# A change to a kernel

A Trainium2 kernel in Tile for eight cores. Each change is traced through the code before it is run; then its result is given, and at the end why.

## The inputs

From the reference program:

~~~python
kernel_name = 'mk_xattn_ffn_d1_seqx_r8_d9a661'
~~~

The reference program's inputs, by name, type and shape, before any split over the cores:

~~~text
x: bfloat16 [2, 512, 128]
ctx_1024: bfloat16 [2, 32, 128]
L0_xattn_Wq: bfloat16 [128, 128]
L0_xattn_Wk: bfloat16 [128, 128]
L0_xattn_Wv: bfloat16 [128, 128]
L0_xattn_Wo: bfloat16 [128, 128]
L0_xattn_bo: bfloat16 [128]
L0_ffn_centroids: bfloat16 [8, 128]
L0_ffn_gamma: bfloat16 [8, 128]
L0_ffn_beta: bfloat16 [8, 128]
L0_ffn_W1: bfloat16 [8, 512, 128]
L0_ffn_b1: bfloat16 [8, 512]
L0_ffn_W2: bfloat16 [8, 128, 512]
L0_ffn_b2: bfloat16 [8, 128]
~~~

## The kernel

This version passes the check below.

~~~python
import numpy as np
import ml_dtypes
from concourse import mybir
import concourse.bass as bass
BF = mybir.dt.bfloat16
F32 = mybir.dt.float32
U32 = mybir.dt.uint32
AF = mybir.ActivationFunctionType
ALU = mybir.AluOpType
AX = mybir.AxisListType
EPS = 1e-5
SCALE = float(np.float32(1.0) / np.sqrt(np.float32(8.0)))
NEG = -1e30
def input_shard_spec():
    return {
        "x": ("core_a", ("core_b", "hbm"), None),
        "ctx_1024": ("core_a", None, None),
    }
def kernel(tc, ins, outs):
    nc = tc.nc
    with tc.tile_pool(name="sb", bufs=1) as sb, \
         tc.tile_pool(name="wk", bufs=3) as wk, \
         tc.tile_pool(name="ps", bufs=1, space=bass.MemoryType.PSUM) as ps:
        with tc.manual_schedule():
            _body(tc, nc, ins, outs[0], sb, wk, ps)
def _body(tc, nc, ins, out, sb, wk, ps):
    def T(shape, dt=BF, name=None):
        return sb.tile(shape, dt, name=name)
    def tp(shape, dt=BF, name=None):
        return ps.tile(shape, dt, name=name, tag="t", bufs=2)
    def hp(shape, dt=F32, name=None):
        return ps.tile(shape, dt, name=name, tag="h", bufs=3)
    V, A, P, PE = nc.vector, nc.scalar, nc.gpsimd, nc.tensor
    ones = T([128, 128], name="ones")
    V.memset(ones[:], 1.0)
    ctx = T([128, 128], name="ctx")
    V.memset(ctx[:], 0.0)
    sm = T([128, 128], name="sm")
    V.memset(sm[:], 0.0)
    zer = T([128, 128], name="zer")
    V.memset(zer[:], 0.0)
    b2p = T([128, 128], name="b2p")
    V.memset(b2p[:], 0.0)
    b1p = T([128, 512], name="b1p")
    V.memset(b1p[:], 0.0)
    b2q = T([128, 128], name="b2q")
    V.memset(b2q[:], 0.0)
    aug = T([128, 128], name="aug")
    V.memset(aug[:], 0.0)
    V.memset(aug[:, 0:1], 1.0)
    IC = T([128, 265], name="IC")
    V.memset(IC[:, 264:265], -1.0 / 128)
    cst = T([128, 3], F32, name="cst")
    V.memset(cst[:, 0:1], EPS)
    V.memset(cst[:, 1:2], float(np.log(SCALE)))
    V.memset(cst[:, 2:3], EPS * EPS)
    iota = T([128, 8], F32, name="iota")
    for e in range(8):
        V.memset(iota[:, e:e + 1], float(e))
    b1x = T([128, 3, 512], name="b1x")
    V.memset(b1x[:], 0.0)
    for i in range(3):
        V.memset(b1x[32 * i + 32:32 * i + 33, i, :], NEG)
    wq_n = T([128, 128], name="wq_n")
    nc.sync.dma_start(out=wq_n[:], in_=ins["L0_xattn_Wq"][:])
    wk_n = T([128, 128], name="wk_n")
    A.dma_start(out=wk_n[:], in_=ins["L0_xattn_Wk"][:])
    A.preload_act_table_set("natural_log_exp_and_others")
    xs = T([128, 128], name="xs")
    nc.sync.dma_start(out=xs[:], in_=ins["x"][0])
    pidt = T([128, 1], U32, name="pidt")
    nc.sync.dma_start(out=pidt[:], in_=nc.partition_id_tensor[:].broadcast_to([128, 1]))
    wv_n = T([128, 128], name="wv_n")
    nc.sync.dma_start(out=wv_n[:], in_=ins["L0_xattn_Wv"][:])
    nc.sync.dma_start(out=sm[0:8], in_=ins["L0_ffn_centroids"][:])
    nc.sync.dma_start(out=sm[8:16], in_=ins["L0_ffn_gamma"][:])
    nc.sync.dma_start(out=sm[16:24], in_=ins["L0_ffn_beta"][:])
    nc.sync.dma_start(out=sm[24:25], in_=ins["L0_xattn_bo"][:].unsqueeze(0))
    w1T = []
    for i in range(4):
        w = T([128, 1024], name=f"w1T{i}")
        nc.sync.dma_start_transpose(
            out=w[:].unsqueeze(1), in_=ins["L0_ffn_W1"][2 * i:2 * i + 2].rearrange("e f d -> (e f) d"))
        w1T.append(w)
    w2T = []
    for i in range(2):
        w = T([128, 4, 512], name=f"w2T{i}")
        nc.sync.dma_start_transpose(
            out=w[:], in_=ins["L0_ffn_W2"][4 * i:4 * i + 4].rearrange("e d f -> (e d) f"))
        w2T.append(w)
    P.dma_start(out=ctx[0:32], in_=ins["ctx_1024"][0])
    ident = T([128, 128], name="ident")
    P.affine_select(out=ident[:], in_=ones[:], pattern=[[-1, 128]], base=0, channel_multiplier=1,
                    compare_op=ALU.is_equal, fill=0.0)
    wo_n = T([128, 128], name="wo_n")
    P.dma_start(out=wo_n[:], in_=ins["L0_xattn_Wo"][:])
    kmg = T([128, 2, 8], name="kmg")
    P.affine_select(out=kmg[:], in_=ones[:, 0:16].rearrange("p (g h) -> p g h", h=8),
                    pattern=[[-64, 2], [-8, 8]], base=0, channel_multiplier=1,
                    compare_op=ALU.is_ge, fill=0.0)
    P.affine_select(out=kmg[:], in_=kmg[:], pattern=[[64, 2], [8, 8]], base=7, channel_multiplier=-1,
                    compare_op=ALU.is_ge, fill=0.0)
    R = T([128, 256], name="R")
    P.affine_select(out=R[:].rearrange("p (h k) -> p h k", k=32),
                    in_=ones[:, 0:32].unsqueeze(1).broadcast_to([128, 8, 32]),
                    pattern=[[0, 8], [-1, 32]], base=0, channel_multiplier=1,
                    compare_op=ALU.is_equal, fill=0.0)
    M0 = T([128, 128], name="M0")
    P.affine_select(out=M0[:], in_=zer[:], pattern=[[1, 128]], base=0, channel_multiplier=-1,
                    compare_op=ALU.is_ge, fill=NEG)
    bm = T([128, 4, 8], name="bm")
    P.affine_select(out=bm[:], in_=ones[:, 0:32].rearrange("p (g h) -> p g h", h=8),
                    pattern=[[-32, 4], [0, 8]], base=0, channel_multiplier=1,
                    compare_op=ALU.is_ge, fill=0.0)
    P.affine_select(out=bm[:], in_=bm[:], pattern=[[32, 4], [0, 8]], base=31, channel_multiplier=-1,
                    compare_op=ALU.is_ge, fill=0.0)
    bmf = bm[:].rearrange("p g e -> p (g e)")
    P.tensor_copy(IC[:, 0:128], ident[:])
    P.tensor_scalar_add(IC[:, 128:256], ident[:], -1.0 / 128)
    P.dma_start(out=b2p[0:5], in_=ins["L0_ffn_b2"][0:5])
    P.dma_start(out=b1p[0:5], in_=ins["L0_ffn_b1"][0:5])
    sel = T([128, 5, 128], name="sel")
    P.affine_select(out=sel[:], in_=ones[:].unsqueeze(1).broadcast_to([128, 5, 128]),
                    pattern=[[-1, 5], [0, 128]], base=0, channel_multiplier=1,
                    compare_op=ALU.is_equal, fill=0.0)
    P.dma_start(out=b1x[0:1], in_=ins["L0_ffn_b1"][5:8].unsqueeze(0))
    P.dma_start(out=b2q[33:98:32], in_=ins["L0_ffn_b2"][5:8])
    dum = ps.tile([128, 128], F32, name="dum", tag="y", bufs=2)
    def warm(n):
        for _ in range(n):
            PE.matmul(dum[:], lhsT=ones[:], rhs=ones[:], start=True, stop=True)
    warm(21)
    pk = tp([128, 256], name="pk")
    PE.transpose(pk[:, 0:128], wk_n[:], ident[:])
    wsum = T([128, 1], F32, name="wsum")
    V.reduce_sum(wsum[:], wq_n[:], axis=AX.X)
    wqc = T([128, 128], name="wqc")
    V.scalar_tensor_tensor(wqc[:], wsum[:].broadcast_to([128, 128]), -1.0 / 128, wq_n[:], op0=ALU.mult, op1=ALU.add)
    kmr = T([128, 8], F32, name="kmr")
    V.tensor_reduce(kmr[:], kmg[:].rearrange("p g h -> p h g"), axis=AX.X, op=ALU.add)
    pq = tp([128, 128], BF, name="pq")
    PE.transpose(pq[:], wqc[:], ident[:])
    pc = hp([128, 128], BF, name="pc")
    PE.transpose(pc[:], ctx[:], ident[:])
    px = hp([128, 128], BF, name="px")
    PE.transpose(px[:], xs[:], ident[:])
    wkT = T([128, 128], name="wkT")
    A.copy(wkT[:], pk[:, 0:128])
    ctxT = T([128, 4, 32], name="ctxT")
    A.copy(ctxT[:], pc[:, 0:32].unsqueeze(1).broadcast_to([128, 4, 32]))
    wqT = T([128, 128], name="wqT")
    V.tensor_copy(wqT[:], pq[:])
    pa = T([128, 1], U32, name="pa")
    V.tensor_scalar(pa[:], pidt[:], 3, None, op0=ALU.bitwise_and)
    xT = T([128, 128], name="xT")
    V.tensor_copy(xT[:], px[:])
    msk = T([128, 128], name="msk")
    V.scalar_tensor_tensor(msk[:], pa[:].broadcast_to([128, 128]), 0.0, M0[:], op0=ALU.is_equal, op1=ALU.mult)
    warm(3)
    pkt = hp([128, 32], name="pkt")
    PE.matmul(pkt[:], lhsT=wkT[:], rhs=ctxT[:, 0, :], start=True, stop=True)
    pqt = tp([128, 128], F32, name="pqt")
    PE.matmul(pqt[:], lhsT=wqT[:], rhs=xT[:], start=True, stop=True)
    warm(1)
    kbd = T([128, 8, 32], name="kbd")
    V.tensor_tensor(
        kbd[:], pkt[:].unsqueeze(1).broadcast_to([128, 8, 32]),
        kmr[:].unsqueeze(2).broadcast_to([128, 8, 32]), op=ALU.mult)
    kbdf = kbd[:].rearrange("p h k -> p (h k)")
    qT = T([128, 128], name="qT")
    A.copy(qT[:], pqt[:])
    st = T([128, 6], F32, name="st")
    mv = T([128, 2], F32, name="mv")
    V.bn_stats(st[:], xs[:])
    V.bn_aggr(mv[:], st[:])
    lv = T([128, 1], F32, name="lv")
    A.activation(lv[:], mv[:, 1:2], AF.Ln, bias=cst[:, 0:1])
    rs = T([128, 1], F32, name="rs")
    A.activation(rs[:], lv[:], AF.Exp, scale=-0.5, bias=cst[:, 1:2])
    sc = [hp([128, 256], name=f"sc{j}") for j in range(2)]
    for j in range(2):
        PE.matmul(sc[j][:], lhsT=msk[:], rhs=R[:], start=True, stop=False, skip_group_check=True)
    for j in range(2):
        r = slice(64 * j, 64 * j + 64)
        PE.matmul(sc[j][:], lhsT=qT[r, :], rhs=kbdf[r, :], start=False, stop=True, skip_group_check=True)
    psm = tp([128, 128], BF, name="psm")
    PE.transpose(psm[:], sm[:], ident[:])
    pv = tp([128, 128], name="pv")
    PE.transpose(pv[:], wv_n[:], ident[:])
    A.copy(IC[:, 256:264], psm[:, 0:8])
    wvT = T([128, 128], name="wvT")
    A.copy(wvT[:], pv[:])
    boB = T([128, 128], name="boB")
    A.copy(boB[:], psm[:, 24:25].broadcast_to([128, 128]))
    gT = T([128, 16], F32, name="gT")
    A.copy(gT[:], psm[:, 8:24])
    warm(4)
    nm = T([128, 16], F32, name="nm")
    sd = T([128, 16, 32], F32, name="sd")
    pr = T([128, 16, 32], name="pr")
    for j in range(2):
        V.tensor_reduce(nm[:, 8 * j:8 * j + 8], sc[j][:].rearrange("p (h k) -> p h k", k=32), axis=AX.X, op=ALU.max)
    for j in range(2):
        V.tensor_tensor(sd[:, 8 * j:8 * j + 8, :], sc[j][:].rearrange("p (h k) -> p h k", k=32),
                        nm[:, 8 * j:8 * j + 8].unsqueeze(2).broadcast_to([128, 8, 32]), op=ALU.subtract)
    pvr = tp([128, 4, 32], F32, name="pvr")
    PE.matmul(pvr[:], lhsT=ctxT[:].rearrange("p a b -> p (a b)"), rhs=wvT[:], start=True, stop=True)
    vx = T([128, 4, 32], name="vx")
    V.tensor_tensor(vx[:], pvr[:], bmf.unsqueeze(1).broadcast_to([128, 4, 32]), op=ALU.mult)
    pwo = tp([128, 265], F32, name="pwo")
    PE.matmul(pwo[:], lhsT=wo_n[:], rhs=IC[:], start=True, stop=True)
    for j in range(2):
        A.activation(pr[:, 8 * j:8 * j + 8, :], sd[:, 8 * j:8 * j + 8, :], AF.Exp, scale=rs[:])
    warm(8)
    prf = pr[:].rearrange("p h k -> p (h k)")
    pT = T([128, 4, 128], name="pT")
    den = T([128, 16], F32, name="den")
    pps = []
    def ptr(g, pp):
        PE.transpose(pp, prf[:, g * 128:(g + 1) * 128], ident[:])
    pp0 = hp([128, 2, 128], BF, name="pp0")
    ptr(0, pp0[:, 0, :])
    ptr(1, pp0[:, 1, :])
    V.reduce_sum(den[:, 0:8], pr[:, 0:8, :], axis=AX.X)
    x2 = ps.tile([128, 256], F32, name="x2", tag="x2")
    PE.matmul(x2[:], lhsT=xT[:], rhs=IC[:, 0:256], start=True, stop=False)
    PE.matmul(x2[:], lhsT=boB[:], rhs=IC[:, 0:256], start=False, stop=False)
    pc8 = tp([128, 8], F32, name="pc8")
    PE.matmul(pc8[:], lhsT=ones[:], rhs=IC[:, 256:264], start=True, stop=True)
    V.reduce_sum(den[:, 8:16], pr[:, 8:16, :], axis=AX.X)
    pp2 = hp([128, 128], BF, name="pp2")
    ptr(2, pp2[:])
    pp3 = hp([128, 128], BF, name="pp3")
    ptr(3, pp3[:])
    A.copy(pT[:, 0:2, :], pp0[:])
    pT2 = T([128, 128], name="pT2")
    V.tensor_copy(pT2[:], pp2[:])
    pT3 = T([128, 128], name="pT3")
    A.copy(pT3[:], pp3[:])
    rec = T([128, 16], F32, name="rec")
    V.reciprocal(rec[:], den[:])
    WW = T([128, 265], name="WW")
    A.copy(WW[:], pwo[:])
    csum = T([128, 8], F32, name="csum")
    A.copy(csum[:], pc8[:])
    warm(3)
    yn = T([128, 128], name="yn")
    def attn_out(i, lhs):
        py = tp([128, 2, 32], F32, name=f"py{i}")
        for g in range(2):
            PE.matmul(py[:, g, :], lhsT=lhs[g], rhs=vx[:, 2 * i + g, :], start=True, stop=True)
        V.tensor_tensor(
            yn[:, 64 * i:64 * i + 64].rearrange("p (h e) -> p h e", e=8),
            py[:].rearrange("p g (h e) -> p (g h) e", e=8),
            rec[:, 8 * i:8 * i + 8].unsqueeze(2).broadcast_to([128, 8, 8]), op=ALU.mult)
    attn_out(0, [pT[:, 0, :], pT[:, 1, :]])
    attn_out(1, [pT2[:], pT3[:]])
    xr = hp([128, 9], F32, name="xr")
    PE.matmul(xr[:], lhsT=xT[:], rhs=IC[:, 256:265], start=True, stop=False)
    PE.matmul(xr[:], lhsT=boB[:], rhs=IC[:, 256:265], start=False, stop=False)
    ys = [ps.tile([128, 3, 128], F32, name=f"y{j}", tag="y", bufs=2) for j in range(2)]
    def yslot(e):
        return ys[e % 2][:, e // 2, :]
    def yinit(e):
        PE.matmul(yslot(e), lhsT=sel[:, e, :], rhs=b2p[:], start=(e < 2), stop=False, skip_group_check=True)
    for e in range(3):
        yinit(e)
    pyt = tp([128, 128], name="pyt")
    PE.transpose(pyt[:], yn[:], ident[:])
    yT = T([128, 128], name="yT")
    V.tensor_copy(yT[:], pyt[:])
    for e in range(3, 5):
        yinit(e)
    PE.matmul(x2[:], lhsT=yT[:], rhs=WW[:, 0:256], start=False, stop=True)
    PE.matmul(xr[:], lhsT=yT[:], rhs=WW[:, 256:265], start=False, stop=True)
    hs = {}
    def bias(e):
        h = hp([128, 4, 128], name=f"h{e}") if e % 5 < 3 else tp([128, 4, 128], F32, name=f"h{e}")
        hs[e] = h
        for c in range(4):
            PE.matmul(h[:, c, :], lhsT=b1p[:, c * 128:(c + 1) * 128], rhs=sel[:, e, :],
                      start=(c == 0), stop=False, skip_group_check=True)
    sq = T([128, 128], name="sq")
    ss = T([128, 1], F32, name="ss")
    A.activation(sq[:], x2[:, 128:256], AF.Square, accum_out=ss[:])
    lv2 = T([128, 2], F32, name="lv2")
    r2 = T([128, 2], F32, name="r2")
    A.activation(lv2[:, 1:2], ss[:], AF.Ln, scale=(1.0 + EPS) / 128, bias=cst[:, 2:3])
    A.activation(r2[:, 1:2], lv2[:, 1:2], AF.Exp, scale=-0.5)
    z = T([128, 128], name="z")
    A.activation(z[:], x2[:, 128:256], AF.Copy, scale=r2[:, 1:2])
    A.activation(lv2[:, 0:1], ss[:], AF.Ln, scale=1.0 / 128, bias=cst[:, 0:1])
    A.activation(r2[:, 0:1], lv2[:, 0:1], AF.Exp, scale=-0.5)
    nmu = T([128, 1], F32, name="nmu")
    V.tensor_copy(nmu[:], xr[:, 8:9])
    S = T([128, 8], F32, name="S")
    V.scalar_tensor_tensor(S[:], csum[:], nmu[:], xr[:, 0:8], op0=ALU.mult, op1=ALU.add)
    mx = T([128, 8], F32, name="mx")
    V.max(mx[:], S[:])
    ix = T([128, 8], U32, name="ix")
    V.max_index(ix[:], mx[:], S[:])
    ixf = T([128, 1], F32, name="ixf")
    V.tensor_copy(ixf[:], ix[:, 0:1])
    V.tensor_scalar(aug[:, 32:128:32], iota[:, 5:8], ixf[:], None, op0=ALU.not_equal)
    V.tensor_scalar(aug[:, 33:128:32], iota[:, 5:8], ixf[:], None, op0=ALU.is_equal)
    for e in range(2):
        bias(e)
    dum2 = tp([128, 128], F32, name="dum2")
    for _ in range(6):
        PE.matmul(dum2[:], lhsT=ones[:], rhs=ones[:], start=True, stop=True)
    bias(2)
    pz = tp([128, 128], name="pz")
    PE.transpose(pz[:], z[:], ident[:])
    pau = tp([128, 128], name="pau")
    PE.transpose(pau[:], aug[:], ident[:])
    zT = T([128, 128], name="zT")
    zTe = {e: T([128, 128], name=f"zT{e}") for e in range(8)}
    def affine(e, eng, src):
        eng.tensor_scalar(zTe[e][:], src, gT[:, e:e + 1], gT[:, 8 + e:9 + e], op0=ALU.mult, op1=ALU.add)
    affine(0, V, pz[:])
    V.tensor_copy(zT[:], pz[:])
    affine(1, V, zT[:])
    affine(2, V, zT[:])
    bias(3)
    augT = T([128, 128], name="augT")
    V.tensor_copy(augT[:], pau[:])
    for e in range(3, 8):
        affine(e, P, zT[:])
    us = T([128, 1], F32, name="us")
    V.tensor_scalar(us[:], mx[:, 0:1], r2[:, 0:1], -80.0, op0=ALU.mult, op1=ALU.max)
    ue = T([128, 1], F32, name="ue")
    al = T([128, 1], F32, name="al")
    gate = T([128, 5], F32, name="gate")
    xk = T([128, 128], F32, name="xk")
    A.copy(xk[:], x2[:, 0:128])
    acc = T([128, 128], F32, name="acc")
    res = T([128, 128], name="res")
    def relu(eng, dst, src):
        if eng is A:
            A.activation(dst, src, AF.Relu)
        else:
            V.tensor_scalar_max(dst, src, 0.0)
    def up(e):
        h = hs[e]
        for c in range(4):
            o = (e % 2) * 512 + c * 128
            PE.matmul(h[:, c, :], lhsT=w1T[e // 2][:, o:o + 128], rhs=zTe[e][:], start=False, stop=(c == 3),
                      skip_group_check=True)
        a = wk.tile([128, 4, 128], BF, name=f"a{e}", tag="a", bufs=5)
        relu(V if e == 5 else A, a[:], h[:])
        return [a[:, c, :] for c in range(4)]
    def biasm(e):
        h = hp([128, 4, 128], name=f"h{e}")
        hs[e] = h
        for c in range(4):
            PE.matmul(h[:, c, :], lhsT=b1x[:, e - 5, c * 128:(c + 1) * 128], rhs=augT[:],
                      start=(c == 0), stop=False, skip_group_check=True)
    def down(e, a):
        dst = yslot(e) if e < 5 else ym[:]
        for c in range(4):
            PE.matmul(dst, lhsT=a[c], rhs=w2T[e // 4][:, c, (e % 4) * 128:(e % 4 + 1) * 128],
                      start=False, stop=(c == 3 and e not in (5, 6)), skip_group_check=True)
    aa = {}
    aa[0] = up(0)
    A.activation(ue[:], us[:], AF.Exp, scale=-1.0)
    aa[1] = up(1)
    bias(4)
    aa[2] = up(2)
    V.scalar_tensor_tensor(acc[:], x2[:, 128:256], r2[:, 0:1], xk[:], op0=ALU.mult, op1=ALU.add)
    V.tensor_scalar_add(ue[:], ue[:], 1.0)
    aa[3] = up(3)
    V.reciprocal(al[:], ue[:])
    V.tensor_scalar(gate[:], iota[:, 0:5], ixf[:], al[:], op0=ALU.is_equal, op1=ALU.mult)
    ym = ps.tile([128, 128], F32, name="ym", tag="x2")
    for e in range(8):
        down(e, aa[e])
        if e < 5:
            V.scalar_tensor_tensor(acc[:], yslot(e), gate[:, e:e + 1], acc[:], op0=ALU.mult, op1=ALU.add)
        if e + 5 < 8:
            biasm(e + 5)
        if e + 4 < 8:
            aa[e + 4] = up(e + 4)
        if e == 3:
            PE.matmul(ym[:], lhsT=augT[:], rhs=b2q[:], start=True, stop=False, skip_group_check=True)
    V.scalar_tensor_tensor(res[:], ym[:], al[:], acc[:], op0=ALU.mult, op1=ALU.add)
    every = T([128, 8, 128], name="every")
    with tc.collective(replica_groups=[list(range(8))], shared_outs=[every[:]], sems=1) as cc:
        (recv,) = cc.sems
        cc.remote_dma_broadcast_einops(every[:], res[:], remote_sem=recv, repeat="R p f -> S p R f")
        cc.wait_inc(recv, 16, acquire=[every[:]])
    nc.sync.dma_start(out=out.rearrange("b (r p) f -> p (b r) f", p=128), in_=every[:])
~~~

## The check

Each version is built for the chip and then run in the instruction-level simulator with its race detector on. The run must end, and the outputs must be finite and agree with the reference within bounds. A version can fail by a data race, a semaphore race, a deadlock, NaN or inf, wrong values, a read of memory that it has not written, or a refusal by the build. The simulator fills memory that was never written with NaN and refuses most reads of bytes that still belong to an earlier tile. Tile gives a tile its slot at its first write; tiles of one tag take their slots in the order in which the code first writes them, while other ready work may be reordered; a deadlock over slots is found when the kernel is built.

## Change 1, to the kernel above

~~~diff
--- before.py
+++ after.py
@@ -58,9 +58,6 @@
     for e in range(8):
         V.memset(iota[:, e:e + 1], float(e))
     b1x = T([128, 3, 512], name="b1x")
-    V.memset(b1x[:], 0.0)
-    for i in range(3):
-        V.memset(b1x[32 * i + 32:32 * i + 33, i, :], NEG)
     wq_n = T([128, 128], name="wq_n")
     nc.sync.dma_start(out=wq_n[:], in_=ins["L0_xattn_Wq"][:])
     wk_n = T([128, 128], name="wk_n")
@@ -123,6 +120,9 @@
     P.affine_select(out=sel[:], in_=ones[:].unsqueeze(1).broadcast_to([128, 5, 128]),
                     pattern=[[-1, 5], [0, 128]], base=0, channel_multiplier=1,
                     compare_op=ALU.is_equal, fill=0.0)
+    P.memset(b1x[:], 0.0)
+    for i in range(3):
+        P.memset(b1x[32 * i + 32:32 * i + 33, i, :], NEG)
     P.dma_start(out=b1x[0:1], in_=ins["L0_ffn_b1"][5:8].unsqueeze(0))
     P.dma_start(out=b2q[33:98:32], in_=ins["L0_ffn_b2"][5:8])
     dum = ps.tile([128, 128], F32, name="dum", tag="y", bufs=2)
@@ -255,9 +255,12 @@
             rec[:, 8 * i:8 * i + 8].unsqueeze(2).broadcast_to([128, 8, 8]), op=ALU.mult)
     attn_out(0, [pT[:, 0, :], pT[:, 1, :]])
     attn_out(1, [pT2[:], pT3[:]])
-    xr = hp([128, 9], F32, name="xr")
-    PE.matmul(xr[:], lhsT=xT[:], rhs=IC[:, 256:265], start=True, stop=False)
-    PE.matmul(xr[:], lhsT=boB[:], rhs=IC[:, 256:265], start=False, stop=False)
+    xrz = tp([128, 320], F32, name="xrz")
+    xr = xrz[:, 0:9]
+    pz = xrz[:, 128:192].bitcast(BF)
+    pau = xrz[:, 256:320].bitcast(BF)
+    PE.matmul(xr, lhsT=xT[:], rhs=IC[:, 256:265], start=True, stop=False)
+    PE.matmul(xr, lhsT=boB[:], rhs=IC[:, 256:265], start=False, stop=False)
     ys = [ps.tile([128, 3, 128], F32, name=f"y{j}", tag="y", bufs=2) for j in range(2)]
     def yslot(e):
         return ys[e % 2][:, e // 2, :]
@@ -272,7 +275,7 @@
     for e in range(3, 5):
         yinit(e)
     PE.matmul(x2[:], lhsT=yT[:], rhs=WW[:, 0:256], start=False, stop=True)
-    PE.matmul(xr[:], lhsT=yT[:], rhs=WW[:, 256:265], start=False, stop=True)
+    PE.matmul(xr, lhsT=yT[:], rhs=WW[:, 256:265], start=False, stop=True)
     hs = {}
     def bias(e):
         h = hp([128, 4, 128], name=f"h{e}") if e % 5 < 3 else tp([128, 4, 128], F32, name=f"h{e}")
@@ -292,9 +295,9 @@
     A.activation(lv2[:, 0:1], ss[:], AF.Ln, scale=1.0 / 128, bias=cst[:, 0:1])
     A.activation(r2[:, 0:1], lv2[:, 0:1], AF.Exp, scale=-0.5)
     nmu = T([128, 1], F32, name="nmu")
-    V.tensor_copy(nmu[:], xr[:, 8:9])
+    V.tensor_copy(nmu[:], xrz[:, 8:9])
     S = T([128, 8], F32, name="S")
-    V.scalar_tensor_tensor(S[:], csum[:], nmu[:], xr[:, 0:8], op0=ALU.mult, op1=ALU.add)
+    V.scalar_tensor_tensor(S[:], csum[:], nmu[:], xrz[:, 0:8], op0=ALU.mult, op1=ALU.add)
     mx = T([128, 8], F32, name="mx")
     V.max(mx[:], S[:])
     ix = T([128, 8], U32, name="ix")
@@ -303,27 +306,19 @@
     V.tensor_copy(ixf[:], ix[:, 0:1])
     V.tensor_scalar(aug[:, 32:128:32], iota[:, 5:8], ixf[:], None, op0=ALU.not_equal)
     V.tensor_scalar(aug[:, 33:128:32], iota[:, 5:8], ixf[:], None, op0=ALU.is_equal)
-    for e in range(2):
+    for e in range(4):
         bias(e)
-    dum2 = tp([128, 128], F32, name="dum2")
-    for _ in range(6):
-        PE.matmul(dum2[:], lhsT=ones[:], rhs=ones[:], start=True, stop=True)
-    bias(2)
-    pz = tp([128, 128], name="pz")
-    PE.transpose(pz[:], z[:], ident[:])
-    pau = tp([128, 128], name="pau")
-    PE.transpose(pau[:], aug[:], ident[:])
+    PE.transpose(pz, z[:], ident[:])
     zT = T([128, 128], name="zT")
     zTe = {e: T([128, 128], name=f"zT{e}") for e in range(8)}
     def affine(e, eng, src):
         eng.tensor_scalar(zTe[e][:], src, gT[:, e:e + 1], gT[:, 8 + e:9 + e], op0=ALU.mult, op1=ALU.add)
-    affine(0, V, pz[:])
-    V.tensor_copy(zT[:], pz[:])
+    affine(0, V, pz)
+    V.tensor_copy(zT[:], pz)
     affine(1, V, zT[:])
     affine(2, V, zT[:])
-    bias(3)
     augT = T([128, 128], name="augT")
-    V.tensor_copy(augT[:], pau[:])
+    V.tensor_copy(augT[:], pau)
     for e in range(3, 8):
         affine(e, P, zT[:])
     us = T([128, 1], F32, name="us")
@@ -363,9 +358,10 @@
     aa = {}
     aa[0] = up(0)
     A.activation(ue[:], us[:], AF.Exp, scale=-1.0)
+    PE.transpose(pau, aug[:], ident[:])
     aa[1] = up(1)
+    aa[2] = up(2)
     bias(4)
-    aa[2] = up(2)
     V.scalar_tensor_tensor(acc[:], x2[:, 128:256], r2[:, 0:1], xk[:], op0=ALU.mult, op1=ALU.add)
     V.tensor_scalar_add(ue[:], ue[:], 1.0)
     aa[3] = up(3)
~~~

### Trace

1. The diff, hunk by hunk.
 - b1x setup: four `V.memset` lines removed from the top.
 - `P.memset` versions of them added before the b1x and b2q DMAs on the Pool queue.
 - xr: the `hp` tile (tag "h") becomes `xrz = tp([128, 320], F32)`, tag "t". Views: xr columns 0:9, pz 128:192 as BF, pau 256:320 as BF.
 - The last xr matmul and two Vector reads use the new names.
 - `bias` runs for e = 0..3 together; dum2 and the separate pz and pau tiles go; the pau transpose leaves this place; the affines and the augT copy read the views.
 - In the up phase, `PE.transpose(pau, aug[:], ident[:])` appears after `up(0)`, and `bias(4)` moves behind `up(2)`.

2. b1x. The tile is [128, 3, 512] BF, in SBUF, so Pool may write it. `P.memset(b1x[:], 0.0)` comes first, then rows 32, 64 and 96 get NEG for i = 0, 1, 2, then `P.dma_start(out=b1x[0:1], ...)` fills row 0. Does anything read b1x in between? The only readers are the matmuls in `biasm(5)` to `biasm(7)`, later in the code. The memsets overlap as writes on Pool, and the Trainium skill (GPSIMD engine) warns that consecutive Pool instructions are no barrier between cores. Here a partition is served by the same core in both memsets, and the DMA's overlap is an access that Tile tracks and orders. Closed.

3. Size and legality of xrz. 320 x 4 = 1280 bytes fit a 2048-byte bank. xr takes bytes 0..35, pz 512..767, pau 1024..1279. 64 fp32 words bitcast to 128 bf16, the width of a transpose. Unit step, even count and a 4-byte start mean each element lands where its view says.

4. Does a transpose disturb xr's accumulation? The Trainium skill (PSUM) says a 2-byte transpose clears the bank's written-bits and overwrites only its words. The xr group is three matmuls: `start=True`, a middle one, then `lhsT=yT ... stop=True`. The pz transpose is later on the same engine queue, when xr is complete; xr's data stays. Closed by the order of the PE lines.

5. Could PE and Vector collide in the shared bank? `nmu` and `S` are read from xrz before the pz transpose in the code; pz is then read by `affine(0, V, pz)` and `tensor_copy(zT[:], pz)`. Accesses by two engines to one bank of one tile are serialised by Tile. No bank conflict follows.

6. Slots of tag "t", bufs=2. Order of first writes: pk, pq, pqt, psm, pv, pvr, pwo, pc8, py0, py1, xrz, pyt, h3, h4. pwo's slot passes to py0 and then to xrz, and pc8's slot to py1 and then to pyt. h3 takes pyt's slot once `V.tensor_copy(yT[:], pyt[:])` is done, ahead of `bias(3)`. h4 needs xrz's slot, so every xrz access must finish; the last in code order is the pau transpose after `up(0)`, on PE ahead of `bias(4)`. No wait points backwards. No cycle.

7. Slots of tag "h", bufs=3. After pp0, pp2 and pp3 come h0, h1, h2, then h5, h6, h7. With xr out of this tag, h0 needs pp0 back, whose reader is `A.copy(pT[:, 0:2, :], pp0[:])`. h5 in trip e=0 needs h0, released by the relu in `up(0)`; h6 in trip 1 needs h1, h7 in trip 2 needs h2. The relus are already issued in each case. Closed.

8. Moved `bias(4)`. h4 is read by `up(4)` in trip e=0, after `bias(4)`. The writer precedes its reader.

9. Who writes pau before its first read? The read is `V.tensor_copy(augT[:], pau)`, directly after the bias and affine lines and before `for e in range(3, 8): affine(e, P, zT[:])`. The only write to columns 256:320 of xrz is `PE.transpose(pau, aug[:], ident[:])`, and that line now stands after `aa[0] = up(0)` and the `ue` activation. Earlier writers of xrz reach columns 0:9 (three matmuls) and 128:192 (the pz transpose) only. So the copy comes ahead of the write in code order.

10. Could Tile still place the copy behind the transpose? Dependencies are tracked from the sequence of traced accesses: at the copy there is no earlier write of those bytes to depend on, and the later transpose becomes a write after a read, so it must wait for the copy. The order read-then-write is thus enforced, on every schedule.

11. What the copy finds. Bytes 1024..1279 of the slot. By step 6 the slot was pwo's, 265 fp32 = 1060 bytes, so 1024..1059 were pwo's bytes and 1060..1279 were written by no listed "t" tile of that slot. If the other slot is taken, its tiles end at 512 bytes or less, and all the bytes are unwritten. Either way the copy reads memory this tile never wrote.

12. Effect further on: augT feeds the three `biasm` calls and `PE.matmul(ym[:], lhsT=augT[:], ...)`, so NaN or stale values would reach `res`. That comes after the faulty read itself.

13. Weighing. The Pool memsets, the shared bank and both slot tags hold. The augT copy precedes the sole writer of pau on every schedule, so the expected first failure is the refused read of unwritten or old bytes; NaN in the output would be only its consequence.

Verdict before the run: it reads memory that it has not written, or goes out of bounds (chance of passing: 2 in 100).

### Result

The version read memory that it had not written, or went out of bounds.

~~~text
concourse.bass_interp.WorkerFailure: Worker process crashed during simulation: 1 (exit code 1), 2 (exit code 1), 3 (exit code 1), 4 (exit code 1), 5 (exit code 1), 6 (exit code 1), 7 (exit code 1), 8 (exit code 1)
Worker 1 raised RuntimeError: Attempt to read data for psum tensor xrz_345 (id: 21) accessed memory that's potentially conflicting with
- pwo_294 (line 30, id: 13)
(The other workers' errors are in this exception's `raised`, and on stderr.)
~~~

## Trying a fix

Steps 9 to 11 found this fault: the read of xrz_345 (id 21) is the augT copy from pau, ahead of the only write there, and pwo_294 (id 13) still owns bytes 1024 to 1059. The copy must follow the moved transpose, which stays.

~~~diff
--- before.py
+++ after.py
@@ -319,5 +319,4 @@
     affine(2, V, zT[:])
     augT = T([128, 128], name="augT")
-    V.tensor_copy(augT[:], pau)
     for e in range(3, 8):
         affine(e, P, zT[:])
@@ -360,4 +359,5 @@
     A.activation(ue[:], us[:], AF.Exp, scale=-1.0)
     PE.transpose(pau, aug[:], ident[:])
+    V.tensor_copy(augT[:], pau)
     aa[1] = up(1)
     aa[2] = up(2)
~~~

The copy now depends on the transpose that fills all of pau, and it still precedes biasm(5), the first reader of augT. On Vector it waits only for work ahead of bias(4), so h4 can take xrz's slot without a cycle. No space is added. The remaining risk is a fault that the stopped run hid, chiefly around the overlapping Pool memsets of b1x, whose cores are counted from different start partitions. Chance of passing: 88 in 100.

The patched version passed the check.

The pass confirms that the copy placed behind the transpose removes the refused read and that both PSUM tags still build; the patched version was not run on a chip. The patch cures the fault. It gives up only the early place of the augT copy on Vector, and keeps the moved transpose and the shared tile. The b1x Pool memsets remain another place to look at.

## Why change 1 failed

The check's text gives one half of the rule: the simulator refuses most reads of bytes that still belong to an earlier tile. The other half is that Tile takes dependencies from the order of the code. Before the change, `PE.transpose(pau[:], aug[:], ident[:])` stood ahead of the augT copy, so the copy was a read after a write and waited for it. A chip would be harmed by the failing version as well (not run): augT would take old PSUM contents, which feed `biasm` and the ym matmul.

The trace in hindsight. Steps 9 to 11 decided it, and the runs bear them out.

Step 2 is false where it says "a partition is served by the same core in both memsets". Cores count from the operand's start partition, so core 0 writes NEG at 32, 64 and 96, which cores 2, 4 and 6 zeroed. The patched version keeps these `P.memset` lines, and it passed with the race detector on. Step 13's claim that "The Pool memsets" hold loses only step 2's reason.

Step 1's "four `V.memset` lines" are two lines, which issue four instructions. Step 12's NaN or stale output was not reached by a run.

To carry over. When a write into a tile, or into a view of one, is moved later in the code, check that every reader that needs it still stands behind it; Tile takes dependencies in code order, so a reader left in front sees the slot's earlier contents.
